# Storage of the destination one-hot tiles for the single-group steps at the end of the edge loop

A Trainium2 kernel in Tile, reviewed for correctness before it was run.

## The reference

~~~python
import numpy as np
import jax
import jax.numpy as jnp
def _softmax(x, axis=-1):
    return jax.nn.softmax(x, axis=axis)
def _gelu(x):
    return jax.nn.gelu(x, approximate=True)
def _silu(x):
    return jax.nn.silu(x)
def _sigmoid(x):
    return jax.nn.sigmoid(x)
def _layernorm(x, axis=-1, eps=1e-05):
    m = jnp.mean(x, axis=axis, keepdims=True)
    v = jnp.var(x, axis=axis, keepdims=True)
    return (x - m) / jnp.sqrt(v + eps)
def _scatter_add(tgt, idx, src, axis=0):
    return tgt.at[idx].add(src)
def _segment_sum(src, seg, n):
    return jax.ops.segment_sum(src, seg, n)
kernel_name = 'mk_gnn_resnorm_d1_gnn_r8_220b8f'
def setup_inputs(seed: int=0):
    np.random.seed(seed)
    _w = jnp.asarray
    def _rec_inputs():
        import jax
        import jax.numpy as jnp
        _gk = jax.random.key(seed)
        x = -0.0005121 + 1.001 * jax.random.normal(jax.random.fold_in(_gk, 1), (6250, 64), jnp.float32)
        _s = jax.random.randint(jax.random.fold_in(_gk, 2), (100000,), 0, 6250, jnp.int32)
        _d = jax.random.randint(jax.random.fold_in(_gk, 3), (100000,), 0, 6250, jnp.int32)
        _loop = jnp.arange(6250, dtype=jnp.int32)
        src = jnp.concatenate([_s, _d, _loop])
        dst = jnp.concatenate([_d, _s, _loop])
        _o = jnp.argsort(dst, stable=True)
        src = src[_o]
        dst = dst[_o]
        edge_attr_64 = -8.16379e-05 + 0.999858 * jax.random.normal(jax.random.fold_in(_gk, 11), (206250, 64), jnp.float32)
        return (x, src, dst, edge_attr_64)
    x, src, dst, edge_attr_64 = _rec_inputs()
    def _L0_gnn_setup():
        import jax, jax.numpy as jnp
        import numpy as np
        N = 6250
        EG = 200000
        IN = 64
        OUT = 64
        H = 4
        D = OUT // H
        key = jax.random.key(seed)
        ks = jax.random.split(key, 12)
        s = 1.0 / np.sqrt(IN)
        return {'x': jax.random.normal(ks[0], (N, IN), jnp.float32), 'edge_attr': jax.random.normal(ks[1], (EG, IN), jnp.float32), 'edge_index': jax.random.randint(ks[2], (2, EG), 0, N, jnp.int32), 'Wq': jax.random.uniform(ks[3], (OUT, IN), jnp.float32, -s, s), 'bq': jax.random.uniform(ks[4], (OUT,), jnp.float32, -s, s), 'Wk': jax.random.uniform(ks[5], (OUT, IN), jnp.float32, -s, s), 'bk': jax.random.uniform(ks[6], (OUT,), jnp.float32, -s, s), 'We': jax.random.uniform(ks[7], (OUT, IN), jnp.float32, -s, s), 'be': jax.random.uniform(ks[8], (OUT,), jnp.float32, -s, s), 'Wv': jax.random.uniform(ks[9], (OUT, IN), jnp.float32, -s, s), 'bv': jax.random.uniform(ks[10], (OUT,), jnp.float32, -s, s)}
    _L0_gnn_all = _L0_gnn_setup()
    _L0_gnn_in = {k: v for k, v in _L0_gnn_all.items() if k in ('Wq', 'bq', 'Wk', 'bk', 'We', 'be', 'Wv', 'bv')}
    del _L0_gnn_all
    return {'x': x, 'src': src, 'dst': dst, 'edge_attr_64': edge_attr_64, 'L0_gnn_Wq': _L0_gnn_in['Wq'], 'L0_gnn_bq': _L0_gnn_in['bq'], 'L0_gnn_Wk': _L0_gnn_in['Wk'], 'L0_gnn_bk': _L0_gnn_in['bk'], 'L0_gnn_We': _L0_gnn_in['We'], 'L0_gnn_be': _L0_gnn_in['be'], 'L0_gnn_Wv': _L0_gnn_in['Wv'], 'L0_gnn_bv': _L0_gnn_in['bv']}
def reference(x, src, dst, edge_attr_64, L0_gnn_Wq, L0_gnn_bq, L0_gnn_Wk, L0_gnn_bk, L0_gnn_We, L0_gnn_be, L0_gnn_Wv, L0_gnn_bv):
    import jax
    import jax.numpy as jnp
    def _L0_gnn_ref(x, edge_attr, edge_index, Wq, bq, Wk, bk, We, be, Wv, bv):
        import jax, jax.numpy as jnp
        import numpy as np
        N = 6250
        EG = 200000
        IN = 64
        OUT = 64
        H = 4
        D = OUT // H
        n = x.shape[0]
        Qh = (x @ Wq.T + bq).reshape(n, H, D)
        Kh = (x @ Wk.T + bk).reshape(n, H, D)
        Vh = (x @ Wv.T + bv).reshape(n, H, D)
        Ee = (edge_attr @ We.T + be).reshape(-1, H, D)
        src = edge_index[0]
        dst = edge_index[1]
        score = (Kh[src] * Qh[dst] * (1.0 / np.sqrt(D)) * Ee).sum(-1)
        score = jnp.exp(jnp.clip(score, -5.0, 5.0))
        msg = Vh[src] * score[..., None]
        wV = jax.ops.segment_sum(msg, dst, num_segments=n)
        return wV.reshape(n, H * D)
    edge_index = jnp.stack([src, dst])
    x = _layernorm(x + _L0_gnn_ref(x, edge_attr_64, edge_index, L0_gnn_Wq, L0_gnn_bq, L0_gnn_Wk, L0_gnn_bk, L0_gnn_We, L0_gnn_be, L0_gnn_Wv, L0_gnn_bv), axis=-1)
    return x
_drawn_inputs = setup_inputs
def setup_inputs(seed=0):
    import zlib
    import numpy as np
    out = dict(_drawn_inputs(seed))
    spreads = {}
    factors = {'L0_gnn_bq': 2.919}
    for name, (base, spread) in spreads.items():
        noise = np.random.default_rng([zlib.crc32(name.encode()), seed]).standard_normal(out[name].shape)
        drawn = base * np.exp(spread * noise) if base else spread * noise
        out[name] = jnp.asarray(drawn.astype(out[name].dtype))
    for name, factor in factors.items():
        out[name] = (out[name] * factor).astype(out[name].dtype)
    return out
~~~

## The kernel before

This version deadlocked:

~~~text
DeadlockException: Deadlock detected!
Tile of_18895 (needed by I-18896, InstTensorTensor from kernel.py::512) is waiting for a slot of tag 'of' (without tag= or offset=, a tile's tag is its name) of pool 'work' (bufs=2); all of that tag's slots are held by of_18844, of_18893.
If the tiles on a line above must be live at the same time, raise bufs= for their tag or give some of them another tag.
  line 878, in kernel: with tile.TileContext(nc) as tc:
~~~

Parts that the change does not touch are left out, as marked.

~~~python
from contextlib import ExitStack
import concourse.bass as bass
import concourse.tile as tile
from concourse import mybir
from concourse._compat import with_exitstack
F32 = mybir.dt.float32
BF16 = mybir.dt.bfloat16
I32 = mybir.dt.int32
AF = mybir.ActivationFunctionType
OP = mybir.AluOpType
AX = mybir.AxisListType
P = 128
N = 6250
C = 64
H = 4
D = C // H
E = 206250
T = -(-E // P)
G = 8
NG = -(-T // G)
STEPS = [(g, 2) for g in range(0, NG - 8, 2)] + [(g, 1) for g in range(NG - 8, NG)]
NS = len(STEPS)
NR2 = 112
ONES = NS - 8
LG = 2
RG = 16
NB = 50
NR = P * NB
RING = 8
STEP = 31
SLACK = 27
BATCHES = 16, 32, 47
KEYS = 26 * 8
W = 42
CB = 10
KVB = 5
XG = 4
TB = 4
PAD = N
SPARE = N + 1
TABLES = 4
BIG = N // P
REST = N - BIG * P
# ... lines 44 to 49 left out
AHEAD = 3
BATCH = 4
FIRST = 2 * AHEAD + 1
LAST = (NG - FIRST + 1) // 4
CUTS = 0, 4, 7, 10, 13, 16, 19, 22, 25
MOST = 4
PIECES = (0, 1), (2, 3), (4, 5), (6, 7)
# ... lines 57 to 63 left out
def layer_norm(nc, pool, acc, p, b):
    mean = pool.tile([P, b], F32, name="mean")[:p]
# ... lines 66 to 68 left out
    sq = pool.tile([P, b, C], F32, name="sq")[:p]
    nc.scalar.activation(sq, acc, AF.Square)
    var = pool.tile([P, b], F32, name="var")[:p]
# ... lines 72 to 77 left out
def tile_gnn(ctx: ExitStack, tc: tile.TileContext, x, xT, wT, bias, beT, weT, eT, src, src_rows, dst,
             dst_rows, out):
    nc = tc.nc
    consts = ctx.enter_context(tc.tile_pool(name="consts", bufs=1))
    dram = ctx.enter_context(tc.tile_pool(name="dram", bufs=1, space=bass.MemoryType.DRAM))
    ctx.enter_context(tc.manual_schedule())
    kv_tab = dram.tile([NR, 2 * C], F32, name="kv_tab")
    q3_tab = dram.tile([NR, 3 * C], BF16, name="q3_tab")
    key_tab = dram.tile([NR2, 2 * G * P], BF16, name="key_tab")
    kv_v = kv_tab.rearrange("(p b) c -> p b c", p=P)
    q3_v = q3_tab.rearrange("(p b) (i c) -> p b i c", p=P, i=3)
    src_i = consts.tile([P, T], I32, name="src_i")
    dst_i = consts.tile([P, T], I32, name="dst_i")
    kvs = [consts.tile([P, 2 * G, 2 * C], F32, name=f"kv{i}") for i in range(KVB)]
# ... lines 92 to 95 left out
    diff = consts.tile([P, P], I32, name="diff")
    nc.gpsimd.iota(diff, pattern=[[1, P]], base=0, channel_multiplier=-1)
    row_i = consts.tile([P, 1], I32, name="row_i")
    nc.gpsimd.iota(row_i, pattern=[[0, 1]], base=0, channel_multiplier=1)
    ident = consts.tile([P, P], F32, name="ident")
    ident_b = consts.tile([P, P], BF16, name="ident_b")
    row = consts.tile([P, 1], F32, name="row")
    row3 = consts.tile([P, 1], F32, name="row3")
    from_row = consts.tile([P, 1], F32, name="from_row")
    upper = consts.tile([P, 1], F32, name="upper")
    half_b = consts.tile([P, 1], BF16, name="half_b")
    row_b = consts.tile([P, 1], BF16, name="row_b")
    minus_row3 = consts.tile([P, 1], F32, name="minus_row3")
    one_p = consts.tile([P, 1], F32, name="one_p")
    ones_b = consts.tile([3, P], BF16, name="ones_b")
    key = consts.tile([P, T, 2], BF16, name="key")
    key_i = consts.tile([P, KEYS], I32, name="key_i")
    base = consts.tile([2, NR2], I32, name="base")
    above = consts.tile([P, 7, 32], F32, name="above")
    below = consts.tile([P, 7, 32], F32, name="below")
    n_wide = consts.tile([1, 1], I32, name="n_wide")
    we_sb = consts.tile([P, 2 * C], F32, name="we_sb")
    be_p = consts.tile([3, G, C], BF16, name="be_p")
    wkv = consts.tile([P, 2, 2 * C], F32, name="wkv")
    w2 = consts.tile([P, 2 * C], F32, name="w2")
    bkv_p = consts.tile([3, 2, 2 * C], BF16, name="bkv_p")
    parts = consts.tile([P, NB // 2, 3, 2, C], BF16, name="parts")
    be_col = consts.tile([P, 1], F32, name="be_col")
    acc = consts.tile([P, RING, C], F32, name="acc")
    loads = ctx.enter_context(tc.tile_pool(name="loads", bufs=4))
    windows = ctx.enter_context(tc.tile_pool(name="windows", bufs=8))
    B = BIG + 1
    y = consts.tile([P, B, C], F32, name="y")
# ... lines 129 to 134 left out
    SRC, FROM, ODD, KB, TO = ({} for _ in range(5))
    def fetch_edges(q):
        lo, hi = q * LG * G // 2, min((q + 1) * LG * G, T) // 2
        et = loads.tile([P, LG * G // 2, P], F32, name="et")
# ... lines 139 to 141 left out
    def fetch_queries(g):
        if g % RG == 0:
            for i in range(2):
                _, vs = nc.values_load_multi_w_load_instructions(
                    base[i:i + 1, g // 2:(g + RG) // 2], engines=[mybir.EngineType.SP], min_val=0,
                    max_val=N, skip_runtime_bounds_check_because="the least of some destinations")
                for k, v in enumerate(vs):
                    at[g + 2 * k + i] = v
        QW[g] = windows.tile([3 * W, C], BF16, name="qw")
        nc.sync.dma_start(QW[g], q3_tab[bass.ds(at[g], W), :].rearrange("n (i c) -> (n i) c", i=3))
    def fetch_sources(m, pool):
        if m < LAST:
            SRC[m] = pool.tile([P, BATCH * P], I32, name="srcs")
# ... lines 155 to 160 left out
    def fetch_keys(g, pool):
        n = tiles_of(g) * P
        KB[g] = pool.tile([3 * W, G * P], BF16, name="kb", bufs=4)
# ... lines 164 to 179 left out
    with tc.tile_pool(name="nodes", bufs=1) as nodes, \
            tc.tile_pool(name="chunks", bufs=2) as chunks, \
            tc.tile_pool(name="npsum", bufs=4, space=bass.MemoryType.PSUM) as npsum:
        nc.vector.memset(acc, 0.0)
        about_i = nodes.tile([NG // 2, 2], I32, name="about_i")
        nc.gpsimd.iota(about_i, pattern=[[STEP, 2]], base=0, channel_multiplier=2 * STEP)
        from_i = nodes.tile([P, 7, 32], I32, name="from_i")
        nc.gpsimd.iota(from_i, pattern=[[32 * STEP + 1, 7], [STEP, 32]], base=P - SLACK,
                       channel_multiplier=0)
        over_i = nodes.tile([P, 6], I32, name="over_i")
        nc.gpsimd.iota(over_i, pattern=[[-16, 6]], base=-16, channel_multiplier=1)
        three_i = nodes.tile([P, W], I32, name="three_i")
        nc.gpsimd.iota(three_i, pattern=[[-3, W]], base=-3, channel_multiplier=1)
        src_x = nodes.tile([P, XG * G], I32, name="src_x")
        nc.scalar.dma_start(src_x, src[:, :XG * G])
        w_sb = nodes.tile([C + 1, 3 * C], F32, name="w_sb")
# ... lines 196 to 198 left out
        tab = tables.enter_context(tc.tile_pool(name="tables", bufs=1))
        xT_sb = tab.tile([C + 1, NR], F32, name="xT_sb")
        rows_i = tab.tile([NR2, 2, G * P], I32, name="rows_i")
        key_rows = tab.tile([NR2, 2, G * P], BF16, name="key_rows")
# ... lines 203 to 211 left out
        bkv_all = nodes.tile([P, 2 * C], F32, name="bkv_all")
        nc.sync.dma_start(bkv_all, bias[:, :2 * C].to_broadcast([P, 2 * C]))
        bkv_sb = nodes.tile([3, 2 * C], F32, name="bkv_sb")
        nc.sync.dma_start(bkv_sb, bias[:, :2 * C].to_broadcast([3, 2 * C]))
        be_sb = nodes.tile([3, C], F32, name="be_sb")
# ... lines 217 to 223 left out
        XS = [x_rows[:, g * G:(g + 1) * G, :] for g in range(XG)]
# ... lines 225 to 232 left out
        about = nodes.tile([NG // 2, 2], F32, name="about")
        nc.vector.tensor_copy(about, about_i)
        over = nodes.tile([P, 6], F32, name="over")
        nc.vector.tensor_scalar(over, over_i, -0.5, None, op0=OP.is_gt)
        more32 = nodes.tile([P, 1], F32, name="more32")
        nc.vector.tensor_reduce(more32, over, axis=AX.X, op=OP.add)
        nc.vector.tensor_scalar(about, about, more32[:NG // 2], None, op0=OP.add)
        three = nodes.tile([P, W], F32, name="three")
# ... lines 241 to 251 left out
        def three_parts(out_, values, n, times):
            part = nodes.tile([3, n], BF16, name="part", bufs=2)
            mask = nodes.tile([3, 1], F32, name="mask", bufs=2)
            cut = nodes.tile([3, n], F32, name="cut", bufs=2)
# ... lines 256 to 268 left out
        most = nodes.tile([NR2, 2], F32, name="most")
        least = nodes.tile([NR2, 2], F32, name="least")
        def destinations():
            turned = npsum.tile([2, NR2], F32, name="ps")
# ... lines 273 to 276 left out
            off = nodes.tile([NG // 2, 2], F32, name="off")
# ... lines 278 to 282 left out
            wide = nodes.tile([NR2, 1], F32, name="wide")
            nc.vector.tensor_reduce(wide, most, axis=AX.X, op=OP.add)
            one = nodes.tile([NR2, 1], F32, name="one")
# ... lines 286 to 291 left out
        def masks():
            nc.vector.tensor_scalar(from_i, from_i, P - 1, None, op0=OP.bitwise_and)
            from_f = nodes.tile([P, 7, 32], F32, name="from_f")
# ... lines 295 to 297 left out
        q3 = nodes.tile([P, NB, 3, C], BF16, name="q3")
# ... lines 299 to 303 left out
        for i in range(NB // CB):
            bs = slice(i * CB, (i + 1) * CB)
            kv_sb = chunks.tile([P, CB, 2 * C], F32, name="kv_sb")
            for b in range(0, CB, 2):
                two = slice(i * CB + b, i * CB + b + 2)
                ps = npsum.tile([P, 2, 3 * C], F32, name="ps")
                for u in range(2):
                    c0 = (i * CB + b + u) * P
                    nc.tensor.matmul(ps[:, u, :], xT_sb[:, c0:c0 + P], w_sb, start=True, stop=True)
                nc.scalar.activation(kv_sb[:, b:b + 2, :], ps[:, :, :2 * C], AF.Copy)
                q = ps[:, :, 2 * C:]
                nc.scalar.activation(q3[:, two, 0], q, AF.Copy)
                nc.vector.tensor_sub(q, q, q3[:, two, 0])
                late.append((q, two))
                if len(late) > 1:
                    rest_of_q()
                if i == 3 and b == 0:
                    nc.vector.tensor_reduce(most, rows_i, axis=AX.X, op=OP.max)
                if i == 3 and b == 6:
                    nc.vector.tensor_reduce(least, rows_i, axis=AX.X, op=OP.min)
            nc.sync.dma_start(kv_v[:, bs, :], kv_sb)
            if i == 0:
                nc.sync.dma_start(rows_i, dst_rows)
            if i == 2:
                nc.sync.dma_start(src_i, src)
                nc.sync.dma_start(dst_i, dst)
        rest_of_q()
        wide, one = destinations()
        pw = npsum.tile([1, 1], F32, name="ps")
        nc.tensor.matmul(pw, wide, one, start=True, stop=True)
        nc.vector.tensor_copy(n_wide, pw)
        tables.close()
        later = ExitStack()
        late_pool = later.enter_context(tc.tile_pool(name="later", bufs=1))
        x_nodes = late_pool.tile([P, NB, C], F32, name="x_nodes")
        nc.vector.memset(x_nodes[3 * P // 4:], 0.0)
        nc.sync.dma_start(q3_v, q3)
        for g in range(4):
            fetch_keys(g, late_pool)
        nc.sync.dma_start(x_nodes[:N // NB], x.rearrange("(p b) c -> p b c", b=NB))
        fetch_sources(0, late_pool)
        weights()
        for q in range(2):
            fetch_edges(q)
        for g in range(4):
            fetch_queries(g)
        for b in range(RING):
            nc.sync.dma_start(acc[:, b, :], x[b * P:(b + 1) * P, :])
        def x_turned(g, h):
            tp = npsum.tile([P, 2, P], F32, name="tp", bufs=2)
            for u in range(2):
                j = 4 * h + 2 * u
                nc.tensor.transpose(tp[:, u, :], XS[g][:, j:j + 2, :].rearrange("p j c -> p (j c)"),
                                    ident)
            xe = nodes.tile([P, 2, P], F32, name="xe", bufs=2)
            nc.scalar.activation(xe, tp, AF.Copy)
            return xe
        def first_kv(g, h, xe):
            pv = npsum.tile([P, 4, 2 * C], F32, name="pv", bufs=2)
            for u in range(2):
                nc.tensor.matmul(pv[:, 2 * u:2 * u + 2, :], xe[:, u, :], wkv, start=True, stop=True)
            nc.vector.tensor_add(kv_of(g)[:, 4 * h:4 * h + 4, :], pv,
                                 bkv_all[:, None, :].to_broadcast([P, 4, 2 * C]))
        def parts_of_x(i, part):
            us = slice(i * 5, (i + 1) * 5)
            xu = x_nodes.rearrange("p (u t) c -> p u t c", t=2)[:, us]
            if part == 2:
                nc.vector.tensor_sub(parts[:, us, 2], xu, parts[:, us, 1])
            else:
                nc.scalar.activation(parts[:, us, part], xu, AF.Copy)
                if part == 0:
                    nc.vector.tensor_sub(xu, xu, parts[:, us, 0])
        order = [(g, h) for g in range(XG) for h in range(2)]
        xe = x_turned(*order[0])
        for i, gh in enumerate(order):
            following = x_turned(*order[i + 1]) if i + 1 < len(order) else None
            first_kv(*gh, xe)
            xe = following
            if i % 2 == 0:
                onehot_rows(i // 2, early_to[i // 2])
                onehot_rows_rest(i // 2)
            if i == 1:
                sources(0, early_from, early_odd)
                keys(0)
            if i < 5:
                parts_of_x(i, 0)
            if 1 <= i < 6:
                parts_of_x(i - 1, 1)
            if 2 <= i < 7:
                parts_of_x(i - 2, 2)
        three_parts(be_p, be_sb, C, G)
        three_parts(bkv_p, bkv_sb, 2 * C, 2)
        masks()
        later.close()
    def edge_values(pe, et, n):
        nc.tensor.matmul(pe[:, :n, :], ones_b, be_p[:, :n, :], start=True, stop=False,
                         skip_group_check=True)
        for u in range(n // 2):
            nc.tensor.matmul(pe[:, 2 * u:2 * u + 2, :], et[:, u, :], we_sb, start=False,
                             stop=u == n // 2 - 1, skip_group_check=True)
    def gather_kv(g, j):
        t = g * G + j
        nc.gpsimd.indirect_dma_start(
            out=kv_of(g)[:, j, :], out_offset=None, in_=kv_tab[:, :],
            in_offset=bass.IndirectOffsetOnAxis(ap=src_i[:, t:t + 1], axis=0))
    for g in range(XG, 2 * KVB):
        for j in range(G):
            if not is_picked(g, j):
                gather_kv(g, j)
    rv = nc.values_load(n_wide[0:1, 0:1], min_val=0, max_val=NR2 * 4)
    with tc.If(rv == 0) as branch:
        with tc.tile_pool(name="work", bufs=2) as work, \
                tc.tile_pool(name="accp", bufs=1) as accp, \
                tc.tile_pool(name="fixed", bufs=1, space=bass.MemoryType.PSUM) as fixed, \
                tc.tile_pool(name="psum", bufs=1, space=bass.MemoryType.PSUM) as psum:
            OH, EB, TERM, MSG, SCORE, HOT = ({} for _ in range(6))
            still = fixed.tile([P, 4 * P], F32, name="still")
            col = still[:, :C].bitcast(BF16)
            block2 = still[:, C:C + NB].bitcast(BF16).rearrange("p (b c) -> p b c", c=2)
            nc.tensor.transpose(col, row_b[:, 0:1].to_broadcast([P, P]), ident_b)
            nc.tensor.transpose(still[:, C:C + NB].bitcast(BF16), half_b[:2 * NB].to_broadcast([2 * NB, P]),
                                ident_b[:2 * NB, :2 * NB])
            room = fixed.tile([P, 4 * P], F32, name="room")
            def of_three(bank):
                return bank[:, :3 * C].rearrange("p (c i) -> p c i", i=3)
            pa = of_three(room)
            rooms = room[:, 4 * C:].rearrange("p (j c) -> p j c", j=2)
            px = [fixed.tile([P, 4 * P], F32, name=f"pick{k}") for k in range(2)]
            xs = [accp.tile([P, 4 * P], F32, name=f"x{k}") for k in range(2)]
            ee = fixed.tile([P, G // 2, P], F32, name="ee")
            qq = fixed.tile([P, G // 2, P], F32, name="qq")
            qe = [fixed.tile([P, G, C], F32, name=f"qe{k}") for k in range(2)]
            def pairs(ap):
                return ap.rearrange("p (a b) -> p a b", b=2)
            def from_odd():
                return (work.tile([P, BATCH * P], BF16, name="from"),
                        work.tile([P, BATCH * P], I32, name="odd"))
            def pieces(g):
                return [(g // 4, c) for c in PIECES[g % 4]] if 0 <= g < 4 * LAST else []
            def hots(m, c):
                lo, hi = CUTS[c], CUTS[c + 1]
                HOT[m, c] = work.tile([P, MOST, BATCH * P], BF16, name="hot", bufs=4)
                shape = [P, hi - lo, BATCH * P // 2, 2]
                nc.vector.tensor_tensor(
                    HOT[m, c][:, :hi - lo].rearrange("p b (a c) -> p b a c", c=2),
                    pairs(FROM[m])[:, None].to_broadcast(shape),
                    block2[:, lo:hi, None, :].to_broadcast(shape), op=OP.is_equal)
            def picks(todo):
                for mc in todo:
                    m, c = mc
                    for u in range(CUTS[c], CUTS[c + 1]):
                        for k in range(3):
                            nc.tensor.matmul(px[m % 2], parts[:, u, k].rearrange("p t c -> p (t c)"),
                                             HOT[mc][:, u - CUTS[c], :], start=u == 0 and k == 0,
                                             stop=u == NB // 2 - 1 and k == 2)
                for mc in todo:
                    HOT.pop(mc)
            def picked(m):
                nc.vector.scalar_tensor_tensor(xs[m % 2], ODD.pop(m), upper, px[m % 2], op0=OP.is_equal,
                                               op1=OP.mult)
            def picked_kv(m, i):
                nc.tensor.matmul(rooms, ones_b, bkv_p, start=True, stop=False, skip_group_check=True)
                for j in range(2):
                    nc.tensor.matmul(rooms[:, j], xs[m % 2][:, (2 * i + j) * P:(2 * i + j + 1) * P], w2,
                                     start=False, stop=j == 1, skip_group_check=True)
            def place_kv(m, i):
                g = FIRST + 4 * m + 2 * i
                n = tiles_of(g)
                nc.scalar.activation(kv_of(g)[:, n - 2:n, :], rooms, AF.Copy)
            def lots(s):
                some = []
                for g in groups_of(s):
                    js = [j for j in range(tiles_of(g)) if not is_picked(g, j)]
                    some += [(g, js[:len(js) // 2]), (g, js[len(js) // 2:])]
                return some
            def release(lot, bank):
                g, js = lot
                seen = kv_of(g)[:, js[0]:js[-1] + 1, C:C + 1].bitcast(BF16)[:, :, 1:]
                nc.tensor.matmul(bank[:1, :len(js)], ident_b[:, :1], seen.rearrange("p j c -> p (j c)"),
                                 start=True, stop=True, skip_group_check=True)
            def gather(lot):
                g, js = lot
                for j in js:
                    gather_kv(g, j)
            def edges(g):
                n = tiles_of(g) // 2
                nc.tensor.matmul(ee[:, :n, :], we_sb, ET[g][:, :n, :], start=True, stop=True)
            def biased(g):
                n = tiles_of(g) // 2
                EB[g] = work.tile([P, G // 2, P], F32, name="eb")
                nc.scalar.activation(EB[g][:, :n], ee[:, :n], AF.Identity, bias=be_col)
            def queries(g):
                n = tiles_of(g)
                for u in range(2):
                    nc.tensor.matmul(qq[u * C:(u + 1) * C, :n // 2, :], QW[g], TO[g][:, u:n:2, :],
                                     start=True, stop=True)
            def terms(g):
                n = tiles_of(g) // 2
                TERM[g] = work.tile([P, G // 2, P], F32, name="term")
                nc.vector.tensor_mul(TERM[g][:, :n], EB.pop(g)[:, :n], qq[:, :n])
            def turn(g):
                for u in range(tiles_of(g) // 2):
                    nc.tensor.transpose(qe[g % 2][:, 2 * u:2 * u + 2, :].rearrange("p j c -> p (j c)"),
                                        TERM[g][:, u, :], ident)
            def onehot_edges(s):
                n, t0 = tiles_in(s), STEPS[s][0] * G
                OH[s] = work.tile([P, 2 * G, P], BF16, name="of")
                shape = [P, n, P // 2, 2]
                nc.vector.tensor_tensor(OH[s].rearrange("p t (a c) -> p t a c", c=2)[:, :n],
                                        pairs(col)[:, None].to_broadcast(shape),
                                        key[:, t0:t0 + n, None, :].to_broadcast(shape),
                                        op=OP.is_equal)
            def products(g):
                n = tiles_of(g)
                prod = work.tile([P, G, C], F32, name="prod", bufs=1)
                nc.vector.tensor_mul(prod[:, :n, :], kv_of(g)[:, :n, :C], qe[g % 2][:, :n, :])
                SCORE[g] = work.tile([P, G, H], F32, name="score", bufs=3)
                score = SCORE[g][:, :n]
                nc.vector.tensor_reduce(score, prod[:, :n, :].rearrange("p g (h d) -> p g h d", h=H),
                                        axis=AX.X, op=OP.add)
                nc.vector.tensor_scalar(score, score, -5.0, 5.0, op0=OP.max, op1=OP.min)
            def weigh(g):
                score = SCORE[g][:, :tiles_of(g)]
                nc.scalar.activation(score, score, AF.Exp)
            def message(g):
                s, k = place_of(g)
                if k == 0:
                    MSG[s] = work.tile([P, 2 * G, C, 3], F32, name="msg")
                n = tiles_of(g)
                nc.vector.tensor_mul(MSG[s][:, k:k + n, :, 0].rearrange("p g (h d) -> p g h d", h=H),
                                     kv_of(g)[:, :n, C:].rearrange("p g (h d) -> p g h d", h=H),
                                     SCORE[g][:, :n, :, None].to_broadcast([P, n, H, D]))
            def split(s):
                n = tiles_in(s)
                msg = MSG[s][:, :n]
                for i in range(2):
                    nc.vector.tensor_sub(msg[:, :, :, i + 1], msg[:, :, :, i],
                                         msg.bitcast(BF16)[:, :, :, 2 * i + 1])
            def pa_of(s):
                return {NS - 3: of_three(px[0]), NS - 2: of_three(px[1])}.get(s, pa)
            def sums(s, between=None):
                n = tiles_in(s)
                for j in range(n):
                    if j == n // 2 and between is not None:
                        release(*between)
                    nc.tensor.matmul(pa_of(s), OH[s][:, j, :], MSG[s][:, j].bitcast(BF16)[:, :, 1::2], start=j == 0, stop=j == n - 1,
                                     skip_group_check=True)
            def total(s):
                t = work.tile([P, C], F32, name="total")
                nc.vector.tensor_reduce(t, pa_of(s), axis=AX.X, op=OP.add)
                return t
            def mask_of(mask, s):
                g = STEPS[s][0]
                return mask[:, g // 32, g % 32:g % 32 + 1]
            def first_row(s):
                return about_where(STEPS[s][0]) - SLACK
            def add(s):
                b = first_row(s) // P
                t = total(s)
                for k, mask in ((b, above), (b + 1, below)):
                    if 0 <= k < BIG + 1:
                        slot = acc[:, k % RING]
                        nc.vector.scalar_tensor_tensor(slot, t, mask_of(mask, s), slot,
                                                       op0=OP.mult, op1=OP.add)
            stats = accp.tile([P, B, 2], F32, name="stats")
            rstd = accp.tile([P, B], F32, name="rstd")
            due = {b: min([s for s in range(NS) if first_row(s) >= (b + 1) * P] + [NS])
                   for b in range(B)}
            assert due[B - 3] <= NS - 4 and due[B - 2] < NS and first_row(NS - 1) // P == B - 1
            assert BATCHES[-1] == B - 2
            def close(b):
                slot = acc[:, b % RING]
                nc.vector.tensor_copy(y[:, b, :], slot)
                if b + RING < B:
                    n = P if b + RING < BIG else REST
                    nc.sync.dma_start(slot[:n], x[(b + RING) * P:(b + RING) * P + n, :])
            def spreads(b):
                six = work.tile([P, 6], F32, name="six")
                nc.vector.bn_stats(six, y[:, b, :])
                nc.vector.bn_aggr(stats[:, b, :], six)
            def roots(lo, hi):
                nc.vector.tensor_scalar(rstd[:, lo:hi], stats[:, lo:hi, 1], 1e-5, None, op0=OP.add)
                nc.scalar.activation(rstd[:, lo:hi], rstd[:, lo:hi], AF.Sqrt)
            def scales(lo, hi):
                nc.vector.reciprocal(rstd[:, lo:hi], rstd[:, lo:hi])
            def norm(b):
                nc.vector.tensor_scalar(y[:, b, :], y[:, b, :], stats[:, b, 0:1], rstd[:, b:b + 1],
                                        op0=OP.subtract, op1=OP.mult)
                n = P if b < BIG else REST
                nc.sync.dma_start(out[b * P:b * P + n, :], y[:n, b, :])
            def last_add(s):
                nc.vector.scalar_tensor_tensor(y[:, B - 1, :], total(s), mask_of(above, s), y[:, B - 1, :],
                                               op0=OP.mult, op1=OP.add)
            closed, scaled, normed = 0, 0, 0
            step_of = {g: s for s in range(NS) for g in groups_of(s)}
            ends = {groups_of(s)[-1]: s for s in range(NS)}
            fetch_sources(1, work)
            for g in range(4, 6):
                fetch_keys(g, work)
            fetch_edges(2)
            for g in range(2):
                edges(g)
                biased(g)
                queries(g)
                terms(g)
            turn(0)
            edges(2)
            biased(2)
            for mc in pieces(0):
                hots(*mc)
            for g in range(NG + 1):
                now, before = g < NG, g > 0
                i, m = g % 4, g // 4
                todo, ahead = pieces(g), pieces(g + 1)
                free = px[(m + 1) % 2]
                first, second, third, going = None, None, None, []
                if now and g >= 2:
                    s = step_of[g]
                    going = lots(s + KVB - 1) if s + KVB - 1 < NS else []
                    if g == groups_of(s)[0]:
                        going = going[:2]
                        first, second = going or (None, None)
                    else:
                        going = going[2:]
                        second, third = going or (None, None)
                if g % LG == 0 and g + 3 * LG < NG:
                    fetch_edges(g // LG + 3)
                if i == 0 and m:
                    fetch_sources(m + 1, work)
                if g + 4 < NG:
                    fetch_queries(g + 4)
                if g + 6 < NG:
                    fetch_keys(g + 6, work)
                done = ends.get(g - 3)
                if NG - 2 <= g < NG:
                    message(g - 1)
                    split(ends[g - 1])
                if g == NG - 1:
                    add(NS - 4)
                    add(NS - 3)
                if now:
                    products(g)
                for mc in ahead[:1]:
                    hots(*mc)
                if done is not None and g < NG - 1:
                    add(done)
                if i == 0 and 0 < m <= LAST:
                    picked(m - 1)
                if first is not None:
                    release(first, px[m % 2] if i == 0 else free)
                if g + 3 < NG:
                    edges(g + 3)
                if i in (1, 3) and 4 <= g < 4 * LAST + 4:
                    picked_kv(m - 1, i // 2)
                picks(todo)
                if second is not None:
                    release(second, free)
                if g + 1 < NG:
                    turn(g + 1)
                if g + 2 < NG:
                    queries(g + 2)
                if g - 2 in ends and g < NG - 1:
                    sums(ends[g - 2], third and (third, free))
                if g == NG - 2:
                    sums(NS - 3)
                if g == NG - 1:
                    sums(NS - 2)
                if i in (0, 2) and 6 <= g < 4 * LAST + 6:
                    place_kv((g - 6) // 4, (g - 6) % 4 // 2)
                if g + 4 < NG:
                    onehot_rows(g + 4, work.tile([3 * W, G, P], BF16, name="to", bufs=4))
                    onehot_rows_rest(g + 4)
                if now:
                    weigh(g)
                else:
                    add(NS - 2)
                if g + 3 < NG:
                    biased(g + 3)
                if i == 2 and g < 4 * LAST:
                    sources(m + 1, *from_odd())
                if before and not NG - 2 <= g < NG:
                    message(g - 1)
                    if g - 1 in ends:
                        split(ends[g - 1])
                for lot in going:
                    gather(lot)
                for h in ([g] if g < NG - 3 else []) + ([g + 1] if NG - 4 <= g < NG - 1 else []):
                    if h not in ends:
                        continue
                    s = ends[h]
                    t0 = STEPS[s][0] * G
                    for t in range(t0, t0 + tiles_in(s)):
                        if t and t % KEYS == 0:
                            keys(t)
                    onehot_edges(s)
                for mc in ahead[1:]:
                    hots(*mc)
                if g + 2 < NG:
                    terms(g + 2)
                if done is not None:
                    while closed < B - 2 and due[closed] <= done + 1:
                        close(closed)
                        spreads(closed)
                        closed += 1
                    if closed in BATCHES and closed > scaled:
                        roots(scaled, closed)
                        scales(scaled, closed)
# ... lines 711 to 728 left out
    with branch.Else():
        sums = [dram.tile([NR, C], F32, name=f"sums{i}") for i in range(TABLES)]
        with tc.tile_pool(name="gconsts", bufs=1) as gc, \
                tc.tile_pool(name="gloads", bufs=3) as loads, \
                tc.tile_pool(name="ggath", bufs=3) as gath, \
                tc.tile_pool(name="gwork", bufs=1) as work, \
                tc.tile_pool(name="gpsum", bufs=2, space=bass.MemoryType.PSUM) as psum:
            zeros = gc.tile([P, CB * C], F32, name="zeros")
# ... lines 737 to 741 left out
            q_tab = dram.tile([NR, C], F32, name="q_tab")
            q_sb = gc.tile([P, NB, C], F32, name="q_sb")
            parts = gc.tile([P, NB, 3, C], BF16, name="parts")
# ... lines 745 to 748 left out
            upto = gc.tile([P, P], F32, name="upto")
            nc.vector.tensor_scalar(upto, diff, 0.0, None, op0=OP.is_le)
            spare = gc.tile([P, 1], F32, name="spare")
            nc.vector.tensor_scalar(spare, row, float(SPARE), None, op0=OP.add)
            dst_f = gc.tile([P, T], F32, name="dst_f")
            nc.vector.tensor_copy(dst_f, dst_i)
            dst_s = gc.tile([P, T], F32, name="dst_s")
            nc.vector.tensor_scalar(dst_s, dst_f, spare, None, op0=OP.subtract)
            ET, Q, AGG, IDX = {}, {}, {}, {}
            def load(g):
                n = tiles_of(g) // 2
                ET[g] = loads.tile([P, G // 2, P], F32, name="get")
                nc.sync.dma_start(ET[g][:, :n, :], eT[:, g * G // 2:g * G // 2 + n, :])
            def gather(g, j):
                if j == 0:
                    Q[g] = gath.tile([P, G, C], F32, name="gq")
                t = g * G + j
                if g >= 2 * KVB or is_picked(g, j):
                    gather_kv(g, j)
                nc.gpsimd.indirect_dma_start(
# ... lines 769 to 775 left out
            def compute(g):
                n = tiles_of(g)
                t0 = g * G
                same = work.tile([P, G, P], F32, name="same")
                count = work.tile([P, G], F32, name="count")
                for b in range(n // 4):
                    pb = psum.tile([P, 4, P], F32, name="gpb")
# ... lines 783 to 790 left out
                rows = work.tile([P, G], F32, name="rows")
                nc.vector.scalar_tensor_tensor(rows[:, :n], count[:, :n], 1.0, dst_s[:, t0:t0 + n],
                                               op0=OP.is_equal, op1=OP.mult)
                IDX[g] = work.tile([P, G], I32, name="idx", bufs=3)
                nc.vector.tensor_scalar(IDX[g][:, :n], rows[:, :n], spare, None, op0=OP.add)
                pe = psum.tile([P, G, C], F32, name="gpe")
                edge_values(pe, ET[g], n)
                prod = work.tile([P, G, C], F32, name="gprod")
                nc.vector.tensor_mul(prod[:, :n, :], kv_of(g)[:, :n, :C], Q[g][:, :n, :])
                nc.vector.tensor_mul(prod[:, :n, :], prod[:, :n, :], pe[:, :n, :])
                score = work.tile([P, G, H], F32, name="gscore")
# ... lines 802 to 807 left out
                AGG[g] = work.tile([P, G, C], F32, name="agg", bufs=2)
                msg = work.tile([P, G, C], F32, name="gmsg")
# ... lines 810 to 812 left out
                pa = psum.tile([P, G, C], F32, name="gpa")
# ... lines 814 to 830 left out
        with tc.tile_pool(name="last", bufs=1) as last:
            B = BIG + 1
# ... lines 833 to 835 left out
            acc = last.tile([P, B, C], F32, name="gacc")
            nc.vector.memset(acc[:, BIG, :], 0.0)
            both(nc.sync.dma_start, acc, x)
            for i, s in enumerate(sums):
                part = last.tile([P, B, C], F32, name="part", bufs=2)
# ... lines 841 to 846 left out
def kernel(x, src, dst, edge_attr_64, L0_gnn_Wq, L0_gnn_bq, L0_gnn_Wk, L0_gnn_bk,
# ... lines 848 to 874 left out
    args = [nc.dram_tensor(n, a.shape, mybir.dt.from_np(a.dtype), kind="ExternalInput").ap()
            for n, a in arrays.items()]
    args.append(nc.dram_tensor("out", (N, C), F32, kind="ExternalOutput").ap())
# ... lines 878 to 881 left out
~~~

## The change

The last eight steps hold one group each, so their one-hot matrix fills only half of a `[P, 2 * G, P]` tile. The change puts two consecutive single-group steps into one tile: the first one of the pair allocates it and the next takes the half from `G` on. The loop builds one-hots ahead near its end, and this should give that lookahead room within the two slots of tag `of` without more SBUF.

~~~diff
--- before.py
+++ after.py
@@ -506,9 +506,12 @@
                     nc.tensor.transpose(qe[g % 2][:, 2 * u:2 * u + 2, :].rearrange("p j c -> p (j c)"),
                                         TERM[g][:, u, :], ident)
             def onehot_edges(s):
                 n, t0 = tiles_in(s), STEPS[s][0] * G
-                OH[s] = work.tile([P, 2 * G, P], BF16, name="of")
+                if s <= ONES or (s - ONES) % 2 == 0:
+                    OH[s] = work.tile([P, 2 * G, P], BF16, name="of")
+                else:
+                    OH[s] = OH[s - 1][:, G:]
                 shape = [P, n, P // 2, 2]
                 nc.vector.tensor_tensor(OH[s].rearrange("p t (a c) -> p t a c", c=2)[:, :n],
                                         pairs(col)[:, None].to_broadcast(shape),
                                         key[:, t0:t0 + n, None, :].to_broadcast(shape),
~~~

## The check

The check is the build for the chip, then a run in the instruction-level simulator with its race detector on. The run must end, and the outputs must be finite and agree with the reference within bounds. The ways it can end:

A. it passes
B. a data race: two accesses to the same memory (SBUF, PSUM or DRAM) that nothing orders, a PSUM bank conflict among them
C. a semaphore race: a wait that different increments can meet, or an increment or clear that is not ordered with a wait and can change what the wait sees
D. deadlock or hang: instructions wait on each other for ever, whether the build finds the cycle, the simulator stops, or the run times out
E. NaN or inf turns up in an output or on the way
F. wrong values: finite, but they differ from the reference by more than the check allows
G. a read of memory that was never written or still holds another tile's data, or an access out of bounds
H. the build refuses the kernel: no space, an operand or instruction that the hardware rules do not allow, or a check of the builder such as low-precision accumulation
I. the chip stops the program with an error

## The review, before the run

**Numbers.** T = 1612, NG = 202 and NS = 105, so `ONES` = 97. Steps 0..96 are double. Steps 97..104 are groups 194..201, with 8 tiles each except group 201, which has 4. After the change the pairs are A = 97/98, B = 99/100, C = 101/102 and D = 103/104.

**Why the old version stuck.** At g = 198 the loop `for h in ([g] if g < NG - 3 else []) + ([g + 1] if NG - 4 <= g < NG - 1 else [])` builds steps 101 and 102 back to back. Step 100 is summed only at g = 199. That makes three live tiles in two slots, which matches the message: of_18893 and of_18895 are consecutive.

**Slots of `of` now.** `sums(ends[g - 2])` comes before `onehot_edges` within each trip.
- A is first written at the end of g = 194. Step 95 was summed at 193, so only step 96 is still held.
- Step 98 writes A's upper half at the end of 195 and needs no slot.
- B is first written at the end of 196. Step 96 was summed at 195, so A and B are held.
- A's last reader is `sums(98)` at 197.
- C is first written at the end of 198 and takes A's slot. Step 102 fills its upper half in the same trip.
- B's last reader is `sums(100)` at 199, and D is first written at the end of 199.
- Step 104 writes D's upper half at the end of 200. No further tile of this tag is allocated.

At most two tiles are live, and every release precedes the allocation that needs it in written order.

**Cross-engine cycle at the tightest handover.** D's first write on VectorE waits for `sums(100)` on TensorE in the same trip.
- Ahead of it, TensorE needs `TERM[200]` (VectorE, g = 198) for `turn(200)`, and `TO[201]` (g = 197) and a free `qq` (`terms(200)`, g = 198) for `queries(201)`.
- `sums(100)` itself needs `split(100)` (g = 198) and `add(99)`, which VectorE issues earlier in g = 199.
- None of these sits behind D's write, so there is no cycle.

**Overlap inside a pair.** The halves are columns 0..7 and 8..15, which are disjoint. Each upper-half write precedes the first read of the lower half: 195 against 196, 197 against 198, both at 198 against 200, and 200 against 201. Even whole-tile dependency tracking adds no backward edge.

**Shapes and initialisation.** `OH[s - 1][:, G:]` is `[P, 8, P]`. The rearrange and `[:, :n]` hold for n = 8 and n = 4. `sums` reads exactly the n tiles that were written. One-hots are built in ascending step order, so `OH[s - 1]` exists and is always a full tile when it is sliced.

**The rest of the tail, which the old build never got through.**
- `msg` has two slots. `MSG[102]` at g = 200 needs `sums(100)` (199). `MSG[103]` at 201 needs `sums(101)` (200). `MSG[104]` at 202 needs `sums(102)` (200). All are satisfied.
- `score` with three slots, and `term` and `eb` with two, hold at most two live tiles each. `prod` is written and read in order on VectorE.
- `hot` takes no new tile there, since `pieces` ends at group 195.
- PSUM: steps 102 and 103 accumulate in `px[0]` and `px[1]`. The last `picked` is at g = 196 and the last `release` at 197. Step 101 uses `room` after `add(100)`, and step 104 uses it after `add(101)`.
- `picked_kv(48, 1)` shares `room` with `pa`. Its group closes before `sums(100)` opens, and the later `start=True` clears only written-bits, not the data that `place_kv(48, 1)` reads at g = 200. The Trainium skill's "PSUM — Partial Sum Buffer" page states that rule.
- Accumulator order: `add(101)` and `add(102)` at 201 and `add(103)` at 202 each follow their sums. `close` at g = 201 uses `done` = 101, so it needs only steps up to 101.

**Numerics and space.** The comparison, operands and dtypes are unchanged. The tile size and `bufs` are unchanged, so SBUF use does not grow.

**Least trust.** The handover at g = 198..200, from `sums(98)` to C and `sums(100)` to D, deserves the least trust. It closes by the order above. What remains is the tail behind it, including the lines left out after the loop.

Chances: A 86%, B 2%, C 1%, D 4%, E 1%, F 3%, G 1%, H 1%, I 1%.

Forecast: A

## The result

The version passed the check. It also gave the right result on a Trainium2 chip.

## Why

**What the earlier build decides.** `ONES` is 97 and `NS` is 105, so steps 97 to 104 hold groups 194 to 201 singly. At g = 198 the loop over `h` yields 198 and 199, so steps 101 and 102 are built one after the other. The numbers in the message fit. Tile of_18893, one number between, tile of_18895 and instruction I-18896 leave room for a single instruction between the two tiles. Only g = 198 writes two one-hots with nothing else between them, and no `keys` call falls there, since 1584 to 1599 holds no multiple of 208.

In code order the waiter is step 102's one-hot write, on VectorE at g = 198. The holders are the tiles of steps 100 and 101. Step 100's reader, `sums(100)`, stands later, on TensorE at g = 199. Three needs of that TensorE stretch sit behind the waiter on VectorE:
- `turn(200)` needs `TERM[200]`, written by `terms(g + 2)` after `onehot_edges(s)` in trip 198.
- `queries(201)` rewrites `qq`, which that same `terms(200)` still has to read.
- `sums(100)` rewrites `pa`, which `add(99)` reads only at g = 199.

With each engine kept in code order, as `tc.manual_schedule()` suggests, any one of these closes the cycle. It is read from the code; the message itself names only the slots.

**Why it holds now.** `OH[s] = OH[s - 1][:, G:]` makes step 102 the upper half of step 101's tile, so that write needs no slot. Pairs 97/98, 99/100, 101/102 and 103/104 are first written at g = 194, 196, 198 and 199.
- The third pair takes the first pair's slot, whose last reader, `sums(98)`, is in trip 197.
- The fourth takes the second pair's slot. Its last reader, `sums(100)`, is in the same trip, but `sums(ends[g - 2], ...)` is written before `onehot_edges(s)`. The latest work that `sums(100)` and the TensorE instructions ahead of it in that trip need from VectorE is `split(100)` and `terms(200)` from g = 198, and `add(99)` earlier in g = 199. Nothing points back to the waiter.

**Why the values hold.** The halves are columns 0 to 7 and 8 to 15, and a single step has at most 8 tiles. `sums` reads `OH[s][:, j, :]` for j below `tiles_in(s)`, which is what was written. Each upper half is written before the lower half is first read, so even whole-tile tracking would add no wait on a later reader.

**The tail behind the old stop.** The old build never got past this place, so only the passing version covers what follows, and its run does so only if the `If` branch was taken. Steps 102 and 103 accumulate in `px[0]` and `px[1]`, after the last `picked` (g = 196) and the last `release` (g = 197). Step 101 uses `room` after `add(100)`, which is written before `sums` in trip 200.

**Small slips (not run).**
- With `[:, :G]`, step 98's write at g = 195 would replace step 97's one-hot before `sums(97)` at g = 196, giving finite wrong sums.
- Without `s <= ONES`, step 0, for which `(s - ONES) % 2` is 1, would look up `OH[-1]`, which does not exist, and the Python that builds the kernel would stop there.
- With `onehot_edges` written before `sums` in trip 199, step 103 would wait on a reader that comes later in code.
- Shifting the pairs by one step would, by the same count, still fit in two slots. The parity is not what makes it work; the sharing is.

**Not settled.** The runs do not show whether dependencies are tracked by whole tile or by half, whether `bufs=3` would have fitted, or whether the `Else` branch was taken. The final `sums(104)` lies in lines left out above and is covered only by the passing result.

## On a chip

A simulator pass leaves open effects of real timing. Two engines meeting in one PSUM bank and quadrant, which the Trainium skill's "PSUM — Partial Sum Buffer" page says ends in an error status and mostly in wrong data, is a case that the check counts among its data races, and it reported none. The reported chip run closes the question of the right result for that run. Nothing shown gives its speed or its behaviour over many runs.

## The review in hindsight

The review was right. The step that decided it was counting slots by trip and then testing the tightest handover across engines: "None of these sits behind D's write, so there is no cycle." That used the real order inside trip 199, with `sums` before `onehot_edges`, and not just the number of live tiles.

There is one real gap. Of the old version it says "That makes three live tiles in two slots", matches that to the message, and shows no cycle. A full tag alone is only a wait. It becomes a deadlock because `terms(200)` and `add(99)`, which the TensorE stretch up to `sums(100)` needs, come after the blocked write on VectorE. Writing that cycle out would have shown which edges the change had to cut. The review tested the same edges for the new code, so the forecast did not suffer.

## What to carry to other kernels

When a change fixes a slot deadlock by letting two steps share a tile, list for each tile the first write and the last read in code order, and check that no more tiles are live than `bufs` allows. Then, where each engine is kept in code order as under `tc.manual_schedule()`, take each handover, the one with the least distance first, and follow what the releasing reader needs on every engine; nothing it needs may stand behind the waiting write. Check that the halves do not overlap and that each half is written before the other half's reader, and recheck the code behind the old stopping point, since no earlier build got past it.
